# A change to a kernel

A Trainium2 kernel in Tile for eight cores. Each change is traced through the code before it is run; then its result is given, and at the end why.

## The inputs

From the reference program:

~~~python
kernel_name = 'mk_flamingo_gated_d1_seqx_r4_59e8da'
~~~

The reference program's inputs, by name, type and shape, before any split over the cores:

~~~text
x: bfloat16 [4, 512, 512]
fside_BxS2xS2_0: bfloat16 [4, 512, 512]
ctx_1024: bfloat16 [4, 512, 256]
g_xattn: bfloat16 [1]
g_ffn: bfloat16 [1]
L0_ffn_gate_w: bfloat16 [16, 512]
L0_ffn_w_gate: bfloat16 [16, 512, 352]
L0_ffn_w_up: bfloat16 [16, 512, 352]
L0_ffn_w_down: bfloat16 [16, 352, 512]
L0_ffn_ws_gate: bfloat16 [512, 704]
L0_ffn_ws_up: bfloat16 [512, 704]
L0_ffn_ws_down: bfloat16 [704, 512]
~~~

## The kernel

This version passes the check below.

~~~python
import concourse.bass as bass
from concourse import mybir
from concourse.libnrt import ArmIdentity, get_dma_mask_from_physical
F32 = mybir.dt.float32
BF = mybir.dt.bfloat16
F16 = mybir.dt.float16
I32 = mybir.dt.int32
U32 = mybir.dt.uint32
ALU = mybir.AluOpType
AF = mybir.ActivationFunctionType
AX = mybir.AxisListType
E = mybir.EngineType
GROUPS = [list(range(8))]
CORES = ("core_a", "core_b", "hbm")
PAIRS = ("core_a", "core_b")
EPS = 1e-6
LN_EPS = 1e-5
MAGIC = 1536.0
BIG = 2048.0
ROWS = 2304
MCH = [(0, 128), (128, 128), (256, 96)]
SCH = [(0, 128), (128, 128), (256, 128), (384, 128), (512, 128), (640, 64)]
def input_shard_spec():
    return {
        "x": (PAIRS, "hbm", None),
        "fside_BxS2xS2_0": (PAIRS, None, None),
        "ctx_1024": (PAIRS, None, None),
        "L0_ffn_w_gate": (CORES, None, None),
        "L0_ffn_w_up": (CORES, None, None),
        "L0_ffn_w_down": (CORES, None, None),
    }
def kernel(tc, ins, outs):
    nc = tc.nc
    V, S, G, T = nc.vector, nc.scalar, nc.gpsimd, nc.tensor
    x_in, w_in, dw_in = ins["x"], ins["fside_BxS2xS2_0"], ins["ctx_1024"]
    out = outs[0]
    phys = {ArmIdentity(k, n=128).logical: k for k in range(128)}
    def after(ins_, *events):
        for e in events:
            tc.add_manual_dep(
                ins_.ins, e.ins.name,
                mybir.DependencyInfo(mybir.DependencyClass.Sync, mybir.DependencyReason.DATA),
                reason="load order",
            )
        return ins_
    with (
        tc.sbuf_pool(name="const", bufs=1) as cp,
        tc.sbuf_pool(name="wts", bufs=1) as wp,
        tc.sbuf_pool(name="work", bufs=1) as sp,
        tc.sbuf_pool(name="rot", bufs=2) as rp,
        tc.psum_pool(name="ps", bufs=7) as pp,
        tc.psum_pool(name="fin", bufs=1) as fp,
        tc.manual_schedule(engines={E.PE, E.Activation, E.DVE, E.Pool, E.SP}),
    ):
        def st(shape, dt=F32, name=None, pool=None, **k):
            return (pool or sp).tile(shape, dt, name=name, **k)
        def ps(shape, dt=F32):
            return pp.tile(shape, dt, name="ps", tag="ps")
        def fl(t):
            return t[:].rearrange("p a b -> p (a b)")
        pid = nc.partition_id()
        x_sb = st([128, 2, 512], BF, "x_sb", wp)
        for j in range(2):
            nc.sync.dma_start(out=x_sb[:, j], in_=x_in[0, j * 128:(j + 1) * 128])
        w_sb = st([128, 4, 512], BF, "w_sb", wp)
        for c in range(2):
            nc.sync.dma_start(out=w_sb[:, 2 * c:2 * c + 2], in_=w_in[0, 256 * c:256 * c + 256].rearrange("(c p) d -> p c d", p=128))
        dw_sb = st([128, 4, 256], BF, "dw_sb", wp)
        gw_sb = st([16, 512], BF, "gw_sb", wp)
        nc.sync.dma_start(out=gw_sb[:], in_=ins["L0_ffn_gate_w"][:, :])
        gx_sb = st([128, 2], BF, "gx_sb", wp)
        nc.sync.dma_start(out=gx_sb[:, 0:1], in_=ins["g_xattn"][:].rearrange("(o k) -> o k", o=1).broadcast_to([128, 1]))
        nc.sync.dma_start(out=gx_sb[:, 1:2], in_=ins["g_ffn"][:].rearrange("(o k) -> o k", o=1).broadcast_to([128, 1]))
        par = pid % 2
        spp = nc.sync.partition_id()
        for o in range(2):
            at = ((spp + o) % 2) * 128
            nc.sync.dma_start(out=dw_sb[:, :, o * 128:o * 128 + 128], in_=dw_in[0].rearrange("(c p) i -> p c i", p=128)[:, :, bass.ds(at, 128)])
        xg = nc.dram_tensor("xg", [2560, 528], BF)
        yp = nc.dram_tensor("yp", [ROWS, 512], BF)
        e255d = nc.dram_tensor("e255d", [16, 512], BF)
        amx_all = st([128, 8, 8], F32, "amx_all")
        ama_all = st([128, 8, 3], F32, "ama_all")
        wq = st([128, 2, 514], F32, "wq")
        m_all = st([128, 8, 32], F16, "m_all")
        parts = [st([128, 8, 256], BF, f"parts{q}") for q in range(4)]
        fin_all = [st([128, 8, 256], BF, f"fin_all{q}") for q in range(4)]
        zero = st([128, 1056], BF, "zero", cp)
        V.memset(zero[:, 0:512], 0.0)
        lneps = st([128, 1], F32, "lneps", cp)
        V.memset(lneps[:], LN_EPS)
        warm = st([128, 1], F32, "warm", cp)
        def table(f):
            S.activation(warm[:], lneps[:], f)
        table(AF.Sqrt)
        iota_i = st([128, 128], I32, "iota_i", cp)
        G.iota(iota_i[:], pattern=[[1, 128]], base=0, channel_multiplier=0)
        col_i = st([128, 1], I32, "col_i", cp)
        G.iota(col_i[:], pattern=[[0, 1]], base=0, channel_multiplier=1)
        iota_f = st([128, 128], F32, "iota_f", cp)
        V.tensor_copy(iota_f[:], iota_i[:])
        col = st([128, 1], F32, "col", cp)
        V.tensor_copy(col[:], col_i[:])
        id32 = st([128, 128], F32, "id32", cp)
        V.tensor_scalar(out=id32[:], in0=iota_f[:], scalar1=col[:], scalar2=None, op0=ALU.is_equal)
        idb = st([128, 128], BF, "idb", cp)
        V.tensor_copy(idb[:], id32[:])
        id16 = st([128, 128], F16, "id16", cp)
        S.copy(id16[:], id32[:])
        hot = fp.tile([128, 512], F32, name="hot")
        def heat(n, cols=512):
            for _ in range(n):
                T.matmul(hot[:, 0:cols], zero[:, 0:128], zero[:, 0:cols], start=True, stop=True)
        heat(6)
        cc_ctx = tc.collective(
            replica_groups=GROUPS, sems=15,
            shared_outs=[amx_all[:], ama_all[:], wq[:], xg[:, :], m_all[:], e255d[:, :]]
            + [t[:] for t in parts] + [t[:] for t in fin_all],
        )
        with cc_ctx as cc:
            sems = cc.sems
            def send(i, dst, src, **kind):
                return cc.remote_dma_broadcast_einops(dst, src, remote_sem=sems[i], **kind)
            def bcast(i, dst, src, **kind):
                inc = send(i, dst, src, **kind)
                return cc.wait_inc(sems[i], inc, acquire=[dst])
            def stats(src, j, mv):
                b6 = rp.tile([128, 6], F32, name="b6")
                V.bn_stats(out=b6[:], in_=src)
                V.bn_aggr(out=mv[:, j], in_=b6[:])
            def rowbc(colt, n, b=None, lo=0):
                b = b or ps([128, n, 128])
                for c in range(n):
                    T.transpose(b[:, lo + c], colt[:, lo + c:lo + c + 1].broadcast_to([128, 128]), id32[:])
                return b
            utri = st([128, 128], F16, "utri", cp)
            G.tensor_scalar(out=utri[:], in0=iota_f[:], scalar1=col[:], scalar2=None, op0=ALU.is_gt)
            ones = st([128, 128], F16, "ones", cp)
            G.memset(ones[:], 1.0)
            nbig = st([128, 128], F16, "nbig", cp)
            G.tensor_scalar(out=nbig[:], in0=id32[:], scalar1=-BIG, scalar2=None, op0=ALU.mult)
            ut32 = st([32, 32], F16, "ut32", cp)
            G.tensor_copy(ut32[:], utri[0:32, 0:32])
            G.memset(ut32[0:16, 16:32], 0.0)
            vi = st([128, 16], I32, "vi", cp)
            G.iota(vi[:].rearrange("p (r j) -> p r j", j=2), pattern=[[128, 8], [1280, 2]], base=-1024, channel_multiplier=1)
            vc = st([128, 16], F32, "vc", cp)
            G.tensor_copy(vc[:], vi[:])
            di = st([128, 2], I32, "di", cp)
            G.iota(di[:], pattern=[[128, 2]], base=0, channel_multiplier=1)
            dump = st([128, 2], F32, "dump", cp)
            G.tensor_copy(dump[:], di[:])
            prevm = st([128, 64], F16, "prevm", cp)
            G.memset(prevm[:], 0.0)
            for r in range(1, 8):
                G.memset(prevm[:, r * 8:r * 8 + r], 1.0)
            iotaL = st([128, 128, 16], F16, "iotaL", cp)
            def iota_part(i):
                G.tensor_scalar(out=iotaL[:, 32 * i:32 * i + 32], in0=iota_i[:, 32 * i:32 * i + 32].unsqueeze(2).broadcast_to([128, 32, 16]), scalar1=-BIG, scalar2=None, op0=ALU.add)
            iota_part(0)
            iota_part(1)
            mv = st([128, 2, 2], F32, "mv")
            sd = st([128, 2], F32, "sd")
            rs = st([128, 2], F32, "rs")
            xn = st([128, 2, 512], F32, "xn")
            ax = st([128, 2, 512], F32, "ax")
            aw = st([128, 4, 512], BF, "aw")
            amx = st([128, 2, 4], F32, "amx")
            for j in range(2):
                stats(x_sb[:, j], j, mv)
                S.activation(sd[:, j:j + 1], mv[:, j, 1:2], AF.Sqrt, bias=lneps[:])
            pT = []
            for j in range(2):
                V.reciprocal(rs[:, j:j + 1], sd[:, j:j + 1])
                V.tensor_scalar(out=xn[:, j], in0=x_sb[:, j], scalar1=mv[:, j, 0:1], scalar2=rs[:, j:j + 1], op0=ALU.subtract, op1=ALU.mult)
                p = ps([128, 4, 128])
                for c in range(4):
                    T.transpose(p[:, c], xn[:, j, c * 128:(c + 1) * 128], id32[:])
                pT.append(p)
            heat(4)
            for c in range(2):
                S.activation(aw[:, 2 * c:2 * c + 2], w_sb[:, 2 * c:2 * c + 2], AF.Abs)
            ta = st([128, 2, 512], BF, "ta")
            V.tensor_tensor(out=ta[:, 0], in0=aw[:, 0], in1=aw[:, 1], op=ALU.max)
            V.tensor_reduce(out=amx[:, 0], in_=pT[0][:], axis=AX.X, op=ALU.max, apply_absolute_value=True)
            V.tensor_reduce(out=amx[:, 1], in_=pT[1][:], axis=AX.X, op=ALU.max, apply_absolute_value=True)
            got1 = bcast(0, amx_all[:], fl(amx), repeat="R p f -> S p R f")
            G.memset(zero[:, 512:1056], 0.0)
            iota_part(2)
            for j in range(2):
                S.activation(ax[:, j], xn[:, j], AF.Abs)
            t1w = st([128, 512], BF, "t1w")
            V.tensor_tensor(out=ta[:, 1], in0=aw[:, 2], in1=aw[:, 3], op=ALU.max)
            V.tensor_tensor(out=t1w[:], in0=ta[:, 0], in1=ta[:, 1], op=ALU.max)
            def colmax_t(t, n):
                p = ps([128, n, 128], BF)
                for c in range(n):
                    T.transpose(p[:, c], t[:, c * 128:(c + 1) * 128], idb[:])
                return p
            def colmax(p, n, name):
                m = st([128, n], F32, name + "m")
                V.tensor_reduce(out=m[:], in_=p[:], axis=AX.X, op=ALU.max, apply_absolute_value=True)
                m1 = st([128, n], F32, name + "m1")
                V.tensor_scalar(out=m1[:], in0=m[:], scalar1=EPS, scalar2=None, op0=ALU.max)
                r = st([128, n], F32, name + "r")
                V.reciprocal(r[:], m1[:])
                return r
            gwc = st([16, 512], F32, "gwc", cp)
            gsum = st([16, 1], F32, "gsum", cp)
            gmean = st([16, 1], F32, "gmean", cp)
            gwT = st([128, 4, 16], F32, "gwT", cp)
            cp_ = colmax_t(t1w, 4)
            gjunk = st([16, 512], BF, "gjunk", cp)
            S.activation(gjunk[:], gw_sb[:], AF.Copy, accum_out=gsum[:])
            wr = colmax(cp_, 4, "cw")
            dwT = st([128, 2, 512], BF, "dwT")
            dp = ps([128, 2, 512], BF)
            for o in range(2):
                for c in range(4):
                    T.transpose(dp[:, o, c * 128:(c + 1) * 128], dw_sb[:, c, o * 128:(o + 1) * 128], idb[:])
            S.copy(dwT[:], dp[:])
            heat(6)
            cdm = st([128, 2], F32, "cdm")
            def cd_max(o):
                V.tensor_reduce(out=cdm[:, o:o + 1], in_=dwT[:, o], axis=AX.X, op=ALU.max, apply_absolute_value=True)
            wsg = st([128, 4, 704], BF, "wsg", wp)
            nc.sync.dma_start(out=wsg[:], in_=ins["L0_ffn_ws_gate"].rearrange("(c p) i -> p c i", p=128))
            wsu = st([128, 4, 704], BF, "wsu", wp)
            after(nc.sync.dma_start(out=wsu[:], in_=ins["L0_ffn_ws_up"].rearrange("(c p) i -> p c i", p=128)), got1)
            wg, wu, wd = [], [], []
            def load_expert(k, got=None):
                a = st([128, 4, 352], BF, f"wg{k}", wp)
                ld = nc.sync.dma_start(out=a[:], in_=ins["L0_ffn_w_gate"][k].rearrange("(c p) i -> p c i", p=128))
                if got is not None:
                    after(ld, got)
                b = st([128, 4, 352], BF, f"wu{k}", wp)
                nc.sync.dma_start(out=b[:], in_=ins["L0_ffn_w_up"][k].rearrange("(c p) i -> p c i", p=128))
                c = st([128, 3, 512], BF, f"wd{k}", wp)
                nc.sync.dma_start(out=c[:, 0:2], in_=ins["L0_ffn_w_down"][k, 0:256].rearrange("(c p) h -> p c h", p=128))
                nc.sync.dma_start(out=c[0:96, 2], in_=ins["L0_ffn_w_down"][k, 256:352])
                wg.append(a); wu.append(b); wd.append(c)
            load_expert(0)
            nc.sync.dma_start(out=xg[1024:1280].rearrange("(p j) d -> p (j d)", j=2), in_=zero[:])
            def smooth(mx, n, wr, name):
                pm = st([128, n], F32, name + "pm")
                V.tensor_reduce(out=pm[:], in_=mx, axis=AX.XY, op=ALU.max)
                q = st([128, n], F32, name + "q")
                V.scalar_tensor_tensor(out=q[:], in0=pm[:], scalar=EPS, in1=wr[:], op0=ALU.max, op1=ALU.mult)
                s = st([128, n], F32, name + "s")
                S.activation(s[:], q[:], AF.Sqrt)
                s2 = st([128, n], F32, name + "s2")
                V.tensor_scalar(out=s2[:], in0=s[:], scalar1=EPS, scalar2=None, op0=ALU.max)
                r = st([128, n], F32, name + "r")
                V.reciprocal(r[:], s2[:])
                return s2, r
            s1, r1 = smooth(amx_all[:, bass.ds((pid // 2) * 2, 2)].rearrange("p r (j c) -> p c r j", c=4), 4, wr, "sm1")
            cd_max(0)
            sb = rowbc(s1, 4)
            sb2 = rowbc(s1, 4)
            rb = rowbc(r1, 4)
            heat(6)
            sbS = st([128, 512], F32, "sbS")
            rbS = st([128, 512], F32, "rbS")
            def scales(rm, sc, inv):
                V.tensor_scalar(out=sc, in0=rm, scalar1=EPS, scalar2=1.0 / 127.0, op0=ALU.max, op1=ALU.mult)
                V.reciprocal(inv, sc)
            def rowmax(mag, row, acc, n):
                junk = rp.tile([128, n], BF, name=f"junk{n}")
                V.tensor_tensor_reduce(out=junk[:], in0=mag, in1=row, scale=1.0, scalar=0.0, op0=ALU.mult, op1=ALU.max, accum_out=acc)
            def quant(src, inv, nk, eng=None):
                q = rp.tile([128, nk * 128], F16, name=f"q{nk}{eng is V}")
                if eng is V:
                    V.tensor_scalar(out=q[:], in0=src, scalar1=inv, scalar2=MAGIC, op0=ALU.mult, op1=ALU.add)
                else:
                    S.activation(q[:], src, AF.Copy, scale=inv, bias=MAGIC)
                p = ps([128, nk, 128], F16)
                for k in range(nk):
                    T.transpose(p[:, k], q[:, k * 128:(k + 1) * 128], id16[:])
                return p
            def evac(eng, dst, p):
                if eng is S:
                    S.activation(dst, p[:], AF.Copy, bias=-MAGIC)
                else:
                    V.tensor_scalar(out=dst, in0=p[:], scalar1=-MAGIC, scalar2=None, op0=ALU.add)
            ws = st([128, 2, 512], F32, "ws")
            xs = st([128, 2, 512], F32, "xs")
            wm = st([128, 2], F32, "wm")
            xm = st([128, 2], F32, "xm")
            winv = st([128, 2], F32, "winv")
            xsc = st([128, 2], F32, "xsc")
            xinv = st([128, 2], F32, "xinv")
            xqT = st([128, 4, 256], BF, "xqT")
            scales_of = lambda o: wq[:, o, 512:514]
            ints_of = lambda o: wq[:, o, 0:512].bitcast(BF).rearrange("p (k e) -> p k e", k=4)
            wsc = scales_of(0)
            w1_ = lambda t, c: t[:, c:c + 1]
            wqs = lambda i: ints_of(0)[:, :, i * 128:(i + 1) * 128]
            xq = lambda j: xqT[:, :, j * 128:(j + 1) * 128]
            def mine(t, i):
                return t[:, bass.ds(par + 2 * i, 1)].rearrange("p o d -> p (o d)")
            def w_max(i):
                rowmax(mine(aw, i), fl(sb), w1_(wm, i), 512)
            def x_max(j):
                rowmax(ax[:, j], fl(rb), w1_(xm, j), 512)
            def sc_(rm, sc):
                V.tensor_scalar(out=sc, in0=rm, scalar1=EPS, scalar2=1.0 / 127.0, op0=ALU.max, op1=ALU.mult)
            S.copy(sbS[:], fl(sb2))
            S.copy(rbS[:], fl(rb))
            G.tensor_tensor(out=ws[:, 1], in0=mine(w_sb, 1), in1=sbS[:], op=ALU.mult)
            G.tensor_tensor(out=xs[:, 0], in0=xn[:, 0], in1=rbS[:], op=ALU.mult)
            w_max(0)
            V.tensor_tensor(out=ws[:, 0], in0=mine(w_sb, 0), in1=fl(sb), op=ALU.mult)
            sc_(w1_(wm, 0), w1_(wsc, 0))
            w_max(1)
            V.reciprocal(w1_(winv, 0), w1_(wsc, 0))
            sc_(w1_(wm, 1), w1_(wsc, 1))
            x_max(0)
            V.reciprocal(w1_(winv, 1), w1_(wsc, 1))
            x_max(1)
            V.tensor_tensor(out=xs[:, 1], in0=xn[:, 1], in1=rbS[:], op=ALU.mult)
            sc_(xm[:], xsc[:])
            p0 = quant(ws[:, 0], w1_(winv, 0), 4)
            heat(1)
            p1 = quant(ws[:, 1], w1_(winv, 1), 4)
            heat(2)
            evac(S, wqs(0), p0)
            V.reciprocal(xinv[:], xsc[:])
            evac(S, wqs(1), p1)
            for arm in tc.SwitchCoreId([E.Pool], n=128):
                me = arm.logical % 8
                to = ArmIdentity(phys[arm.logical - me + (me ^ 1)], n=128).pa
                mask = get_dma_mask_from_physical(arm.pa.phys, to.phys)
                back = get_dma_mask_from_physical(to.phys, arm.pa.phys)
                cc.remote_dma(wq[:, 1], wq[:, 0], remote_sem=sems[4], pid=to.pnc, routing_id=to.rid, dma_engine_mask=mask)
                gotp = cc.wait_inc(sems[4], bin(back).count("1"), acquire=[wq[:, 1]])
            xscb_p = rowbc(xsc, 2)
            xscb = st([128, 256], F32, "xscb")
            px1 = quant(xs[:, 1], w1_(xinv, 1), 4, V)
            heat(1)
            px0 = quant(xs[:, 0], w1_(xinv, 0), 4)
            heat(1)
            S.copy(xscb[:], fl(xscb_p))
            table(AF.Silu)
            tg = st([128, 2], F32, "tg", cp)
            S.activation(tg[:], gx_sb[:], AF.Tanh)
            evac(V, xq(1), px1)
            evac(V, xq(0), px0)
            cd_max(1)
            cdm1 = st([128, 2], F32, "cdm1")
            V.tensor_scalar(out=cdm1[:], in0=cdm[:], scalar1=EPS, scalar2=None, op0=ALU.max)
            dr = st([128, 2], F32, "dr")
            V.reciprocal(dr[:], cdm1[:])
            iota_part(3)
            G.tensor_scalar(out=gmean[:], in0=gsum[:], scalar1=1.0 / 512.0, scalar2=None, op0=ALU.mult)
            G.tensor_scalar(out=gwc[:], in0=gw_sb[:], scalar1=gmean[:], scalar2=None, op0=ALU.subtract)
            aT = st([128, 2, 256], F32, "aT")
            ama = st([128, 3], F32, "ama")
            hs = st([128, 2, 2, 256], F32, "hs")
            sg = st([128, 2, 256], F32, "sg")
            hp = {}
            for o in range(2):
                for i in range(2):
                    hp[o, i] = ps([128, 256])
                    for k in range(4):
                        T.matmul(hp[o, i][:], ints_of(o)[:, k, i * 128:(i + 1) * 128], xqT[:, k], start=(k == 0), stop=(k == 3))
            def hid(o, i):
                V.scalar_tensor_tensor(out=hs[:, o, i], in0=hp[o, i][:], scalar=w1_(scales_of(o), i), in1=xscb[:], op0=ALU.mult, op1=ALU.mult)
                if i == 0:
                    S.activation(sg[:, o], hs[:, o, 0], AF.Silu)
            def unit(o):
                V.tensor_tensor(out=aT[:, o], in0=sg[:, o], in1=hs[:, o, 1], op=ALU.mult)
            def unit_max(o):
                V.tensor_reduce(out=ama[:, o:o + 1], in_=aT[:, o], axis=AX.X, op=ALU.max, apply_absolute_value=True)
            hid(0, 0)
            hid(0, 1)
            unit(0)
            hid(1, 0)
            unit_max(0)
            S.copy(ama[:, 2:3], ama[:, 0:1])
            hid(1, 1)
            unit(1)
            unit_max(1)
            pg = ps([128, 4, 16])
            for c in range(4):
                T.transpose(pg[:, c], gwc[:, c * 128:(c + 1) * 128], id32[0:16, 0:16])
            got2 = bcast(1, ama_all[:], ama[:], repeat="R p f -> S p R f")
            xT = xs[:].rearrange("p j (c q) -> p j c q", c=4)
            pxT = []
            for j in range(2):
                p = ps([128, 4, 128], BF)
                for c in range(4):
                    T.transpose(p[:, c], x_sb[:, j, c * 128:(c + 1) * 128], idb[:])
                pxT.append(p)
            S.copy(xT[:, 0], pxT[0][:])
            table(AF.Sqrt)
            S.copy(gwT[:], pg[:])
            S.copy(xT[:, 1], pxT[1][:])
            lgx_p = ps([128, 2, 16])
            def logits_x(j):
                for c in range(4):
                    T.matmul(lgx_p[:, j], xT[:, j, c], gwT[:, c], start=(c == 0), stop=(c == 3))
            heat(9)
            logits_x(0)
            heat(3)
            fl2 = st([128, 2], F32, "fl2")
            V.scalar_tensor_tensor(out=fl2[:], in0=ama[:, 0:2], scalar=EPS, in1=dr[:], op0=ALU.max, op1=ALU.mult)
            V.tensor_scalar(out=fl2[:], in0=fl2[:], scalar1=EPS * EPS, scalar2=None, op0=ALU.max)
            load_expert(1, gotp)
            wsd = st([128, 6, 512], BF, "wsd", wp)
            after(nc.sync.dma_start(out=wsd[:, 0:5], in_=ins["L0_ffn_ws_down"][0:640].rearrange("(c p) h -> p c h", p=128)), got2)
            nc.sync.dma_start(out=wsd[0:64, 5], in_=ins["L0_ffn_ws_down"][640:704])
            yz = yp[:, :].rearrange("(q p j) d -> p q (j d)", p=128, j=2)
            def zero_rows(q0, q1):
                return nc.sync.dma_start(out=yz[:, q0:q1], in_=zero[:, 0:1024].unsqueeze(1).broadcast_to([128, q1 - q0, 1024]))
            zero_rows(0, 5)
            pair = (pid // 2) * 2 + (pid + 1) % 2
            q3 = st([128, 2], F32, "q3")
            for c in range(2):
                V.tensor_scalar(out=q3[:, c:c + 1], in0=ama_all[:, bass.ds(pair, 1), 1 + c], scalar1=dr[:, c:c + 1], scalar2=fl2[:, c:c + 1], op0=ALU.mult, op1=ALU.max)
            s3 = st([128, 2], F32, "s3")
            S.activation(s3[:], q3[:], AF.Sqrt)
            r3 = st([128, 2], F32, "r3")
            V.reciprocal(r3[:], s3[:])
            asT = st([128, 2, 256], F32, "asT")
            dm = st([128, 4], F32, "dm")
            am = st([128, 2], F32, "am")
            dsc = st([128, 4], F32, "dsc")
            dinv = st([128, 4], F32, "dinv")
            asc = st([128, 2], F32, "asc")
            ainv = st([128, 2], F32, "ainv")
            dst = st([128, 4], F32, "dst")
            dqT = st([128, 2, 512], BF, "dqT")
            aqT = st([128, 2, 256], BF, "aqT")
            def ds_mul(eng, o, half):
                cs = slice(256 * half, 256 * half + 256)
                if eng is S:
                    S.activation(ws[:, o, cs], dwT[:, o, cs], AF.Copy, scale=s3[:, o:o + 1])
                else:
                    V.tensor_scalar(out=ws[:, o, cs], in0=dwT[:, o, cs], scalar1=s3[:, o:o + 1], scalar2=None, op0=ALU.mult)
            def rows(src, b):
                p = ps([128, 2, 256])
                for c in range(2):
                    for o in range(2):
                        T.transpose(p[:, c, o * 128:(o + 1) * 128], src[:, o, 256 * b + c * 128:256 * b + c * 128 + 128], id32[:])
                return p
            qd = st([128, 4, 256], F16, "qd")
            q32 = ws[:].rearrange("p a (b c) -> p (a b) c", b=2)
            def quant_pair(p, inv, dst_, engs, ev, at=None):
                q = [rp.tile([128, 256], F16, name=f"qd{engs[c] is V}")[:] if at is None else qd[:, at + c] for c in range(2)]
                t = ps([128, 2, 256], F16)
                for c in range(2):
                    if engs[c] is V:
                        V.tensor_scalar(out=q[c], in0=p[:, c], scalar1=w1_(inv, c), scalar2=MAGIC, op0=ALU.mult, op1=ALU.add)
                    else:
                        S.activation(q[c], p[:, c], AF.Copy, scale=w1_(inv, c), bias=MAGIC)
                    for k in range(2):
                        T.transpose(t[:, k, c * 128:(c + 1) * 128], q[c][:, k * 128:(k + 1) * 128], id16[:])
                    heat(1, 256)
                return t
            def ints32(eng, c):
                eng.tensor_scalar(out=q32[:, c], in0=qd[:, c], scalar1=-MAGIC, scalar2=None, op0=ALU.add)
            def row_max(p, m):
                V.tensor_reduce(out=m, in_=p[:], axis=AX.X, op=ALU.max, apply_absolute_value=True)
            ds_mul(S, 0, 0)
            ds_mul(V, 1, 0)
            for o in range(2):
                V.tensor_scalar(out=asT[:, o], in0=aT[:, o], scalar1=r3[:, o:o + 1], scalar2=None, op0=ALU.mult)
            ds_mul(S, 0, 1)
            ds_mul(S, 1, 1)
            pd0 = rows(ws, 0)
            pa0 = rows(asT, 0)
            pd1 = rows(ws, 1)
            logits_x(1)
            lgx = st([128, 2, 16], F32, "lgx")
            S.copy(lgx[:], lgx_p[:])
            row_max(pd0, dm[:, 0:2])
            row_max(pa0, am[:])
            sc_(dm[:, 0:2], dsc[:, 0:2])
            sc_(am[:], asc[:])
            V.reciprocal(dinv[:, 0:2], dsc[:, 0:2])
            V.reciprocal(ainv[:], asc[:])
            row_max(pd1, dm[:, 2:4])
            te0 = quant_pair(pd0, dinv[:, 0:2], dqT[:, :, 0:256], (S, S), V, 0)
            ints32(G, 0)
            ints32(G, 1)
            te1 = quant_pair(pa0, ainv, aqT[:], (S, V), V)
            sc_(dm[:, 2:4], dsc[:, 2:4])
            evac(V, dqT[:, :, 0:256], te0)
            V.reciprocal(dinv[:, 2:4], dsc[:, 2:4])
            V.tensor_scalar(out=dst[:], in0=dsc[:], scalar1=tg[:, 0:1], scalar2=None, op0=ALU.mult)
            dscb_p = rowbc(dst, 4)
            dscb = st([128, 512], F32, "dscb")
            gs_ = st([128, 4, 16], F32, "gs_")
            V.tensor_tensor(out=gs_[:], in0=gwT[:], in1=dst[:].unsqueeze(2).broadcast_to([128, 4, 16]), op=ALU.mult)
            te2 = quant_pair(pd1, dinv[:, 2:4], dqT[:, :, 256:512], (S, S), V, 2)
            ints32(G, 2)
            evac(V, aqT[:], te1)
            ints32(V, 3)
            evac(V, dqT[:, :, 256:512], te2)
            aq32 = asT
            S.copy(dscb[:], fl(dscb_p))
            evac(S, aq32[:], te1)
            gp = ps([128, 2, 16])
            for c in range(4):
                for k in range(2):
                    T.matmul(gp[:, k], q32[:, c, k * 128:(k + 1) * 128], gs_[:, c], start=(c == 0 and k == 0), stop=(c == 3 and k == 1))
            gq = st([128, 2, 16], F32, "gq")
            V.tensor_copy(gq[:], gp[:])
            x1 = st([128, 2, 512], F32, "x1")
            m8 = st([128, 2, 8], F32, "m8")
            i8 = st([128, 2, 8], U32, "i8")
            mv2 = st([128, 2, 2], F32, "mv2")
            sd2 = st([128, 2], F32, "sd2")
            rs2 = st([128, 2], F32, "rs2")
            nb = st([128, 2], F32, "nb")
            nrs = st([128, 2], F32, "nrs")
            xb = st([128, 2, 512], BF, "xb")
            t1 = st([128, 2, 512], F32, "t1")
            yp_ = []
            lg2 = None
            for j in range(2):
                y = ps([128, 512])
                for k in range(2):
                    T.matmul(y[:], aqT[:, k, j * 128:(j + 1) * 128], dqT[:, k], start=(k == 0), stop=(k == 1))
                yp_.append(y)
            lg2 = ps([128, 2, 16])
            for j in range(2):
                for k in range(2):
                    T.matmul(lg2[:, j], aq32[:, k, j * 128:(j + 1) * 128], gq[:, k], start=(k == 0), stop=(k == 1))
            hiT = st([128, 4, 256], BF, "hiT")
            o12 = st([128, 2, 2, 16], F32, "o12")
            own = st([128, 2, 16], F16, "own")
            lg = st([128, 2, 16], F32, "lg")
            b6 = st([128, 6], F32, "b6x")
            S.activation(t1[:, 1], yp_[1][:], AF.Copy, scale=asc[:, 1:2])
            G.tensor_tensor(out=t1[:, 1], in0=t1[:, 1], in1=dscb[:], op=ALU.mult)
            V.scalar_tensor_tensor(out=t1[:, 0], in0=yp_[0][:], scalar=asc[:, 0:1], in1=dscb[:], op0=ALU.mult, op1=ALU.mult)
            for j in range(2):
                V.scalar_tensor_tensor(out=lg[:, j], in0=lg2[:, j], scalar=asc[:, j:j + 1], in1=lgx[:, j], op0=ALU.mult, op1=ALU.add)
            V.tensor_tensor(out=x1[:, 0], in0=t1[:, 0], in1=x_sb[:, 0], op=ALU.add)
            for j in range(2):
                V.max(out=m8[:, j], in_=lg[:, j])
            V.bn_stats(out=b6[:], in_=x1[:, 0])
            for j in range(2):
                V.max_index(out=i8[:, j], in_max=m8[:, j], in_values=lg[:, j])
            V.bn_aggr(out=mv2[:, 0], in_=b6[:])
            for e in range(2):
                V.tensor_tensor(out=o12[:, e], in0=iota_f[:, 0:16].unsqueeze(1).broadcast_to([128, 2, 16]), in1=i8[:, :, e:e + 1].broadcast_to([128, 2, 16]), op=ALU.is_equal)
            V.tensor_tensor(out=own[:], in0=o12[:, 0], in1=o12[:, 1], op=ALU.add)
            bcast(2, m_all[:], fl(own), repeat="R p f -> S p R f")
            G.tensor_tensor(out=x1[:, 1], in0=t1[:, 1], in1=x_sb[:, 1], op=ALU.add)
            heat(6)
            z = st([128, 2], F32, "z")
            e2 = st([128, 2, 2], F32, "e2")
            def gather_x(j):
                return send(3, xg[1280 * j:1280 * j + 1024, 0:512].rearrange("(r p) d -> r p d", r=8), xb[:, j], repeat="R p f -> S R p f", local_sem=sems[14])
            S.activation(sd2[:, 0:1], mv2[:, 0, 1:2], AF.Sqrt, bias=lneps[:])
            V.reciprocal(rs2[:, 0:1], sd2[:, 0:1])
            V.tensor_scalar(out=xb[:, 0], in0=x1[:, 0], scalar1=mv2[:, 0, 0:1], scalar2=rs2[:, 0:1], op0=ALU.subtract, op1=ALU.mult)
            inc = gather_x(0)
            stats(x1[:, 1], 1, mv2)
            S.activation(sd2[:, 1:2], mv2[:, 1, 1:2], AF.Sqrt, bias=lneps[:])
            V.reciprocal(rs2[:, 1:2], sd2[:, 1:2])
            table(AF.Exp)
            V.tensor_scalar(out=xb[:, 1], in0=x1[:, 1], scalar1=mv2[:, 1, 0:1], scalar2=rs2[:, 1:2], op0=ALU.subtract, op1=ALU.mult)
            V.tensor_scalar(out=nrs[:], in0=rs2[:], scalar1=-1.0, scalar2=None, op0=ALU.mult)
            inc += gather_x(1)
            V.tensor_tensor(out=nb[:], in0=m8[:, :, 0], in1=nrs[:], op=ALU.mult)
            for j in range(2):
                p = ps([128, 4, 128], BF)
                for c in range(4):
                    T.transpose(p[:, c], xb[:, j, c * 128:(c + 1) * 128], idb[:])
                V.tensor_copy(hiT[:, :, j * 128:(j + 1) * 128], p[:])
                heat(2)
            for j in range(2):
                ex = rp.tile([128, 16], F32, name="ex")
                S.activation(ex[:], lg[:, j], AF.Exp, bias=nb[:, j:j + 1], scale=rs2[:, j:j + 1], accum_out=z[:, j:j + 1])
                S.activation(e2[:, j], m8[:, j, 0:2], AF.Exp, bias=nb[:, j:j + 1], scale=rs2[:, j:j + 1])
            table(AF.Silu)
            rz = st([128, 2], F32, "rz")
            V.reciprocal(rz[:], z[:])
            ew = st([128, 2, 2], F32, "ew")
            w12 = st([128, 2, 2, 16], F32, "w12")
            wown = st([128, 2, 16], F16, "wown")
            V.tensor_tensor(out=ew[:], in0=e2[:], in1=rz[:].unsqueeze(2).broadcast_to([128, 2, 2]), op=ALU.mult)
            for e in range(2):
                V.tensor_tensor(out=w12[:, e], in0=o12[:, e], in1=ew[:, :, e:e + 1].broadcast_to([128, 2, 16]), op=ALU.mult)
            V.tensor_tensor(out=wown[:], in0=w12[:, 0], in1=w12[:, 1], op=ALU.add)
            inc += send(3, xg[:, 512:528].rearrange("(j q) d -> j q d", j=2)[:, 0:1024].rearrange("j (r p) d -> r p j d", r=8), wown[:].bitcast(BF), repeat="R p j f -> S R p j f")
            aS = st([128, 6, 256], BF, "aS")
            def up_mm(wt, xT, o, n):
                p = ps([128, 256])
                for k in range(4):
                    T.matmul(p[0:n], wt[:, k, o:o + n], xT[:, k], start=(k == 0), stop=(k == 3))
                return p
            def up_act(dst, pgt, put, n):
                gs = rp.tile([128, 256], F32, name="gs")
                S.activation(gs[0:n], pgt[0:n], AF.Silu)
                V.tensor_tensor(out=dst, in0=gs[0:n], in1=put[0:n], op=ALU.mult)
            def up_piece(wt_g, wt_u, xT, dst, o, n):
                up_act(dst, up_mm(wt_g, xT, o, n), up_mm(wt_u, xT, o, n), n)
            def shared(m):
                o, n = SCH[m]
                up_piece(wsg, wsu, hiT, aS[0:n, m], o, n)
            Mk = st([128, 2, 16], F16, "Mk")
            V.tensor_copy(Mk[:].rearrange("p k (r j) -> p k r j", j=2),
                          m_all[:].rearrange("p r (j e) -> p r j e", j=2)[:, :, :, bass.ds(pid * 2, 2)].rearrange("p r j k -> p k r j"))
            Mkf = fl(Mk)
            pcnt = ps([32, 1])
            T.matmul(pcnt[:], Mkf, ones[:, 0:1], start=True, stop=True)
            cnt = st([32, 1], F16, "cnt")
            V.tensor_copy(cnt[:], pcnt[:])
            pos = ps([128, 2, 16])
            T.matmul(fl(pos), utri[:], Mkf, start=True, stop=False)
            T.matmul(fl(pos), nbig[:], Mkf, start=False, stop=False)
            T.matmul(fl(pos), cnt[:].broadcast_to([32, 128]), ut32[:], start=False, stop=True)
            sg0 = up_mm(wsg, hiT, 0, 128)
            su0 = up_mm(wsu, hiT, 0, 128)
            heat(1)
            ge = st([128, 2, 16], F32, "ge")
            V.tensor_scalar(out=ge[:], in0=pos[:], scalar1=128.0 - BIG, scalar2=None, op0=ALU.is_ge)
            lo = st([128, 2, 16], F16, "lo")
            V.scalar_tensor_tensor(out=lo[:], in0=ge[:], scalar=-128.0, in1=pos[:], op0=ALU.mult, op1=ALU.add)
            R = st([128, 2, 16, 2], F16, "R")
            G.tensor_tensor(out=R[:, :, :, 1], in0=vc[:].unsqueeze(1).broadcast_to([128, 2, 16]), in1=ge[:], op=ALU.mult)
            G.tensor_tensor(out=R[:, :, :, 0], in0=vc[:].unsqueeze(1).broadcast_to([128, 2, 16]), in1=R[:, :, :, 1], op=ALU.subtract)
            L = st([128, 2, 128, 16], F16, "L")
            idx = st([128, 2, 2], U32, "idx")
            row = st([128, 2, 2], U32, "row")
            spare = st([128, 2, 2], F32, "spare")
            xe = st([128, 2, 2, 528], BF, "xe")
            cc.wait_inc(sems[3], inc, acquire=[xg[:, :]])
            pi = [ps([128, 32, 2]) for k in range(2)]
            def slots(k, i):
                V.tensor_tensor(out=L[:, k, :, i:i + 8], in0=iotaL[:, :, i:i + 8], in1=lo[:, k, i:i + 8].unsqueeze(1).broadcast_to([128, 128, 8]), op=ALU.is_equal)
            last_gather = [None]
            def gather(k):
                for i in range(16):
                    T.matmul(pi[k][:], L[:, k, :, i], R[:, k, i].unsqueeze(1).broadcast_to([128, 32, 2]), start=(i == 0), stop=(i == 15))
                V.tensor_scalar(out=idx[:, k], in0=pi[k][:, 0], scalar1=1024.0, scalar2=None, op0=ALU.add)
                for hh in range(2):
                    last_gather[0] = G.indirect_dma_start(out=xe[:, k, hh], out_offset=None, in_=xg[:, :],
                                         in_offset=bass.IndirectOffsetOnAxis(ap=idx[:, k, hh:hh + 1], axis=0))
            slots(0, 0)
            slots(0, 8)
            slots(1, 0)
            gather(0)
            slots(1, 8)
            up_act(aS[:, 0], sg0, su0, 128)
            sg1 = up_mm(wsg, hiT, 128, 128)
            gather(1)
            after(zero_rows(5, 9), last_gather[0])
            up_act(aS[:, 1], sg1, up_mm(wsu, hiT, 128, 128), 128)
            shared(2)
            xeT = st([128, 2, 4, 256], BF, "xeT")
            aE = st([128, 2, 3, 256], BF, "aE")
            eo = st([128, 2, 2, 512], BF, "eo")
            e255 = st([128, 2, 512], BF, "e255")
            wsl = st([128, 2, 2], F32, "wsl")
            def turn(k, hh, eng):
                p = ps([128, 4, 128], BF)
                for c in range(4):
                    T.transpose(p[:, c], xe[:, k, hh, c * 128:(c + 1) * 128], idb[:])
                if eng is S:
                    S.copy(xeT[:, k, :, hh * 128:(hh + 1) * 128], p[:])
                else:
                    V.tensor_copy(xeT[:, k, :, hh * 128:(hh + 1) * 128], p[:])
            def slot_w(k):
                V.tensor_copy(wsl[:, k], xe[:, k, :, bass.ds(pid * 2 + 512 + k, 1)].bitcast(F16))
            def gate_up(k, m):
                o, n = MCH[m]
                up_piece(wg[k], wu[k], xeT[:, k], aE[0:n, k, m], o, n)
            def down_e(k, hh):
                p = ps([128, 512])
                for m, (o, n) in enumerate(MCH):
                    T.matmul(p[:], aE[0:n, k, m, hh * 128:(hh + 1) * 128], wd[k][0:n, m], start=(m == 0), stop=(m == 2))
                if hh:
                    S.activation(eo[:, k, 1], p[:], AF.Copy, scale=wsl[:, k, 1:2])
                else:
                    V.tensor_scalar(out=eo[:, k, 0], in0=p[:], scalar1=wsl[:, k, 0:1], scalar2=None, op0=ALU.mult)
                return p
            def scatter(k):
                prev = None
                for hh in (1, 0):
                    sc = G.indirect_dma_start(out=yp[:, :], out_offset=bass.IndirectOffsetOnAxis(ap=row[:, k, hh:hh + 1], axis=0),
                                              in_=eo[:, k, hh], in_offset=None, **({"compute_op": ALU.add} if k == 1 else {}))
                    if prev is not None:
                        tc.declare_no_dep(sc.ins, prev.ins, reason="rows of one expert are distinct")
                    prev = sc
            def half_mm(p, wt, o, n, hh):
                t = slice(hh * 128, hh * 128 + 128)
                for k in range(4):
                    T.matmul(p[0:n, t], wt[:, k, o:o + n], xeT[:, 0, k, t], start=(k == 0), stop=(k == 3))
            early = [(ps([128, 256]), ps([128, 256])) for m in range(2)]
            turn(0, 0, V)
            half_mm(early[0][0], wg[0], *MCH[0], 0)
            turn(0, 1, V)
            half_mm(early[0][1], wu[0], *MCH[0], 0)
            half_mm(early[1][0], wg[0], *MCH[1], 0)
            half_mm(early[1][1], wu[0], *MCH[1], 0)
            slot_w(0)
            for m in range(2):
                for p, wt in zip(early[m], (wg[0], wu[0])):
                    half_mm(p, wt, *MCH[m], 1)
                up_act(aE[:, 0, m], *early[m], 128)
            turn(1, 0, S)
            turn(1, 1, V)
            gate_up(0, 2)
            slot_w(1)
            gate_up(1, 0)
            for k in range(2):
                V.scalar_tensor_tensor(out=spare[:, k], in0=pi[k][:, 0], scalar=0.0, in1=dump[:], op0=ALU.is_equal, op1=ALU.mult)
                V.scalar_tensor_tensor(out=row[:, k], in0=pi[k][:, 0], scalar=1024.0, in1=spare[:, k], op0=ALU.add, op1=ALU.add)
            pA = down_e(0, 1)
            down_e(0, 0)
            scatter(0)
            gate_up(1, 1)
            gate_up(1, 2)
            S.copy(e255[96:128, 0], pA[96:128])
            pB = {(hh, c): ps([128, 256]) for hh in (1, 0) for c in range(2)}
            for hh, m in ((1, 0), (1, 1), (0, 0), (1, 2), (0, 1), (0, 2)):
                o, n = MCH[m]
                for c in range(2):
                    T.matmul(pB[hh, c][:], aE[0:n, 1, m, hh * 128:(hh + 1) * 128], wd[1][0:n, m, c * 256:(c + 1) * 256], start=(m == 0), stop=(m == 2))
            for hh in (1, 0):
                S.activation(eo[:, 1, hh, 0:256], pB[hh, 0][:], AF.Copy, scale=wsl[:, 1, hh:hh + 1])
                V.tensor_scalar(out=eo[:, 1, hh, 256:512], in0=pB[hh, 1][:], scalar1=wsl[:, 1, hh:hh + 1], scalar2=None, op0=ALU.mult)
            for c in range(2):
                S.copy(e255[96:128, 1, c * 256:(c + 1) * 256], pB[1, c][96:128])
            scatter(1)
            Mm = st([128, 8, 32], F16, "Mm")
            V.tensor_tensor(out=Mm[:], in0=m_all[:], in1=prevm[:, bass.ds(pid * 8, 8)].unsqueeze(2).broadcast_to([128, 8, 32]), op=ALU.mult)
            ms = st([128, 16], F32, "ms")
            V.tensor_reduce(out=ms[:], in_=Mm[:].rearrange("p r (j e) -> p e r j", j=2), axis=AX.XY, op=ALU.add)
            msh = st([128, 16], F16, "msh")
            V.tensor_copy(msh[:], ms[:])
            for m in (3, 4, 5):
                shared(m)
            pe = ps([128, 2, 16])
            for j in range(2):
                T.matmul(pe[:, j], ones[:], msh[:], start=True, stop=False)
                if j == 1:
                    T.matmul(pe[:, j], ones[:], own[:, 0], start=False, stop=False)
                T.matmul(pe[:, j], utri[:], own[:, j], start=False, stop=True)
            wvb = st([128, 2, 16], BF, "wvb")
            V.scalar_tensor_tensor(out=wvb[:], in0=pe[:], scalar=256.0, in1=wown[:], op0=ALU.is_ge, op1=ALU.mult)
            wvT = st([16, 2, 128], BF, "wvT")
            inc5 = send(5, e255d[:, :].rearrange("(r k) d -> r (k d)", k=2).unsqueeze(0), e255[127:128].rearrange("p k d -> p (k d)"), repeat="R p f -> S p R f")
            quarters = [(j, h) for j in range(2) for h in range(2)]
            def exchange(q):
                j, h = quarters[q]
                return send(6 + q, parts[q][:], yp[1280 * j:1280 * j + 1024, 256 * h:256 * h + 256], rearrange="R (S p) f -> S p R f", local_sem=sems[14])
            inc6 = [exchange(q) for q in range(3)] + [None]
            cc.wait_inc(sems[5], inc5, acquire=[e255d[:, :]])
            e255s = st([16, 512], BF, "e255s")
            nc.sync.dma_start(out=e255s[:], in_=e255d[:, :])
            fin = [ps([128, 256]) for q in range(4)]
            def down(q):
                j, h = quarters[q]
                cs = slice(256 * h, 256 * h + 256)
                for m, (o, n) in enumerate(SCH):
                    T.matmul(fin[q][:], aS[0:n, m, j * 128:(j + 1) * 128], wsd[0:n, m, cs], start=(m == 0), stop=False)
            def late(q):
                j, h = quarters[q]
                T.matmul(fin[q][:], wvT[:, j], e255s[:, 256 * h:256 * h + 256], start=False, stop=False)
            down(0)
            pv = ps([16, 2, 128], BF)
            for j in range(2):
                T.transpose(pv[:, j], wvb[:, j], idb[:])
            V.tensor_copy(wvT[:], pv[:])
            down(1)
            down(2)
            for q in range(3):
                late(q)
            def combine(q):
                j, h = quarters[q]
                cc.wait_inc(sems[6 + q], inc6[q], acquire=[parts[q][:]])
                for r in range(8):
                    T.matmul(fin[q][:], idb[:], parts[q][:, r], start=False, stop=(r == 7))
                V.scalar_tensor_tensor(out=fin_all[q][:, 0], in0=fin[q][:], scalar=tg[:, 1:2], in1=x1[:, j, 256 * h:256 * h + 256], op0=ALU.mult, op1=ALU.add)
            def deliver(qs, then=None):
                for arm in tc.SwitchCoreId([E.Pool, E.SP], n=128):
                    me = arm.logical % 8
                    base = arm.logical - me
                    dst0 = ArmIdentity(phys[base], n=128).pa
                    if then is not None and not me:
                        inc6[then] = exchange(then)
                    for q in qs:
                        j, h = quarters[q]
                        if me:
                            mask = get_dma_mask_from_physical(arm.pa.phys, dst0.phys)
                            cc.remote_dma(fin_all[q][:, me], fin_all[q][:, 0], remote_sem=sems[10 + q], pid=dst0.pnc, routing_id=dst0.rid, dma_engine_mask=mask)
                        else:
                            tot = sum(bin(get_dma_mask_from_physical(ArmIdentity(phys[base + i], n=128).pa.phys, arm.pa.phys)).count("1") for i in range(1, 8))
                            cc.wait_inc(sems[10 + q], tot, acquire=[fin_all[q][:]])
                            nc.sync.dma_start(out=out[:].rearrange("b (r j p) d -> j p (b r) d", r=2, j=2)[j, :, :, 256 * h:256 * h + 256], in_=fin_all[q][:])
                    if then is not None and me:
                        inc6[then] = exchange(then)
            combine(0)
            deliver([0], then=3)
            combine(1)
            down(3)
            late(3)
            combine(2)
            combine(3)
            deliver([1, 2, 3])
            cc.wait_inc(sems[14], 6 * G.remote_dma_broadcast_local_sem_inc, acquire_for_writing=[yp[:, :], xb[:]], block_collective=True)
~~~

## The check

Each version is built for the chip and then run in the instruction-level simulator with its race detector on. The run must end, and the outputs must be finite and agree with the reference within bounds. A version can fail by a data race, a semaphore race, a deadlock, NaN or inf, wrong values, a read of memory that it has not written, or a refusal by the build. The simulator fills memory that was never written with NaN and refuses most reads of bytes that still belong to an earlier tile. Tile gives a tile its slot at its first write; tiles of one tag take their slots in the order in which the code first writes them, while other ready work may be reordered; a deadlock over slots is found when the kernel is built.

## Change 1, to the kernel above

~~~diff
--- before.py
+++ after.py
@@ -401,7 +401,6 @@
                     T.matmul(lgx_p[:, j], xT[:, j, c], gwT[:, c], start=(c == 0), stop=(c == 3))
             heat(9)
             logits_x(0)
-            heat(3)
             fl2 = st([128, 2], F32, "fl2")
             V.scalar_tensor_tensor(out=fl2[:], in0=ama[:, 0:2], scalar=EPS, in1=dr[:], op0=ALU.max, op1=ALU.mult)
             V.tensor_scalar(out=fl2[:], in0=fl2[:], scalar1=EPS * EPS, scalar2=None, op0=ALU.max)
@@ -472,7 +471,6 @@
             pd1 = rows(ws, 1)
             logits_x(1)
             lgx = st([128, 2, 16], F32, "lgx")
-            S.copy(lgx[:], lgx_p[:])
             row_max(pd0, dm[:, 0:2])
             row_max(pa0, am[:])
             sc_(dm[:, 0:2], dsc[:, 0:2])
@@ -484,28 +482,35 @@
             ints32(G, 0)
             ints32(G, 1)
             te1 = quant_pair(pa0, ainv, aqT[:], (S, V), V)
+            S.copy(lgx[:], lgx_p[:])
+            gs_ = st([128, 4, 16], F32, "gs_")
+            gp = ps([128, 2, 16])
+            gq = st([128, 2, 16], F32, "gq")
+            def down_scale(h):
+                cs = slice(2 * h, 2 * h + 2)
+                V.tensor_scalar(out=dst[:, cs], in0=dsc[:, cs], scalar1=tg[:, 0:1], scalar2=None, op0=ALU.mult)
+                V.tensor_tensor(out=gs_[:, cs], in0=gwT[:, cs], in1=dst[:, cs].unsqueeze(2).broadcast_to([128, 2, 16]), op=ALU.mult)
+            def router_down(c):
+                for k in range(2):
+                    T.matmul(gp[:, k], q32[:, c, k * 128:(k + 1) * 128], gs_[:, c], start=(c == 0 and k == 0), stop=(c == 3 and k == 1))
             sc_(dm[:, 2:4], dsc[:, 2:4])
+            down_scale(0)
+            V.reciprocal(dinv[:, 2:4], dsc[:, 2:4])
             evac(V, dqT[:, :, 0:256], te0)
-            V.reciprocal(dinv[:, 2:4], dsc[:, 2:4])
-            V.tensor_scalar(out=dst[:], in0=dsc[:], scalar1=tg[:, 0:1], scalar2=None, op0=ALU.mult)
+            router_down(0)
+            router_down(1)
+            down_scale(1)
             dscb_p = rowbc(dst, 4)
             dscb = st([128, 512], F32, "dscb")
-            gs_ = st([128, 4, 16], F32, "gs_")
-            V.tensor_tensor(out=gs_[:], in0=gwT[:], in1=dst[:].unsqueeze(2).broadcast_to([128, 4, 16]), op=ALU.mult)
             te2 = quant_pair(pd1, dinv[:, 2:4], dqT[:, :, 256:512], (S, S), V, 2)
-            ints32(G, 2)
             evac(V, aqT[:], te1)
+            ints32(V, 2)
             ints32(V, 3)
             evac(V, dqT[:, :, 256:512], te2)
             aq32 = asT
             S.copy(dscb[:], fl(dscb_p))
             evac(S, aq32[:], te1)
-            gp = ps([128, 2, 16])
-            for c in range(4):
-                for k in range(2):
-                    T.matmul(gp[:, k], q32[:, c, k * 128:(k + 1) * 128], gs_[:, c], start=(c == 0 and k == 0), stop=(c == 3 and k == 1))
-            gq = st([128, 2, 16], F32, "gq")
-            V.tensor_copy(gq[:], gp[:])
+            router_down(2)
             x1 = st([128, 2, 512], F32, "x1")
             m8 = st([128, 2, 8], F32, "m8")
             i8 = st([128, 2, 8], U32, "i8")
@@ -523,6 +528,8 @@
                 for k in range(2):
                     T.matmul(y[:], aqT[:, k, j * 128:(j + 1) * 128], dqT[:, k], start=(k == 0), stop=(k == 1))
                 yp_.append(y)
+                if j == 0:
+                    router_down(3)
             lg2 = ps([128, 2, 16])
             for j in range(2):
                 for k in range(2):
@@ -535,20 +542,20 @@
             S.activation(t1[:, 1], yp_[1][:], AF.Copy, scale=asc[:, 1:2])
             G.tensor_tensor(out=t1[:, 1], in0=t1[:, 1], in1=dscb[:], op=ALU.mult)
             V.scalar_tensor_tensor(out=t1[:, 0], in0=yp_[0][:], scalar=asc[:, 0:1], in1=dscb[:], op0=ALU.mult, op1=ALU.mult)
+            V.tensor_copy(gq[:], gp[:])
+            V.tensor_tensor(out=x1[:, 0], in0=t1[:, 0], in1=x_sb[:, 0], op=ALU.add)
+            V.bn_stats(out=b6[:], in_=x1[:, 0])
             for j in range(2):
                 V.scalar_tensor_tensor(out=lg[:, j], in0=lg2[:, j], scalar=asc[:, j:j + 1], in1=lgx[:, j], op0=ALU.mult, op1=ALU.add)
-            V.tensor_tensor(out=x1[:, 0], in0=t1[:, 0], in1=x_sb[:, 0], op=ALU.add)
+            V.bn_aggr(out=mv2[:, 0], in_=b6[:])
             for j in range(2):
                 V.max(out=m8[:, j], in_=lg[:, j])
-            V.bn_stats(out=b6[:], in_=x1[:, 0])
             for j in range(2):
                 V.max_index(out=i8[:, j], in_max=m8[:, j], in_values=lg[:, j])
-            V.bn_aggr(out=mv2[:, 0], in_=b6[:])
             for e in range(2):
                 V.tensor_tensor(out=o12[:, e], in0=iota_f[:, 0:16].unsqueeze(1).broadcast_to([128, 2, 16]), in1=i8[:, :, e:e + 1].broadcast_to([128, 2, 16]), op=ALU.is_equal)
             V.tensor_tensor(out=own[:], in0=o12[:, 0], in1=o12[:, 1], op=ALU.add)
             bcast(2, m_all[:], fl(own), repeat="R p f -> S p R f")
-            G.tensor_tensor(out=x1[:, 1], in0=t1[:, 1], in1=x_sb[:, 1], op=ALU.add)
             heat(6)
             z = st([128, 2], F32, "z")
             e2 = st([128, 2, 2], F32, "e2")
@@ -558,6 +565,7 @@
             V.reciprocal(rs2[:, 0:1], sd2[:, 0:1])
             V.tensor_scalar(out=xb[:, 0], in0=x1[:, 0], scalar1=mv2[:, 0, 0:1], scalar2=rs2[:, 0:1], op0=ALU.subtract, op1=ALU.mult)
             inc = gather_x(0)
+            V.tensor_tensor(out=x1[:, 1], in0=t1[:, 1], in1=x_sb[:, 1], op=ALU.add)
             stats(x1[:, 1], 1, mv2)
             S.activation(sd2[:, 1:2], mv2[:, 1, 1:2], AF.Sqrt, bias=lneps[:])
             V.reciprocal(rs2[:, 1:2], sd2[:, 1:2])
~~~

### Trace

1. The diff, hunk by hunk.
 - Hunk 1 drops `heat(3)`, which writes only `hot`.
 - Hunk 2 removes `S.copy(lgx[:], lgx_p[:])` from before `row_max(pd0, ...)`.
 - Hunk 3 puts that copy after `te1`, and allocates `gs_`, `gp` (tag `ps`) and `gq` there. It splits the scaling into `down_scale(h)` and the router product into `router_down(c)`, and moves the reciprocal ahead of `evac(V, ..., te0)`. It moves `ints32` for chunk 2 from G to V, and drops the old gp loop together with `V.tensor_copy(gq[:], gp[:])`.
 - Hunk 4 puts `router_down(3)` after the first `y`.
 - Hunk 5 puts `V.tensor_copy(gq[:], gp[:])` after the `t1[:, 0]` line, reorders `x1`, `bn_stats`, `lg` and `bn_aggr`, and drops the G add into `x1[:, 1]`.
 - Hunk 6 makes that add on V after `gather_x(0)`.

2. `heat(3)`: its matmuls carry no semaphore lines of their own and no later line reads `hot`. The dropped instructions supply no data.

3. Does the later `lgx` copy starve the seven `ps` slots? From `lgx_p` onward, first writes come in the order `lgx_p`, `pd0`, `pa0`, `pd1`, `te0`, `te1`, `gp`, which makes seven live at most, once `pg` and the two `pxT` tiles have gone. Those three are read by S copies ahead of all this (`xT[:, 0]`, `gwT`, `xT[:, 1]`). The eighth, `dscb_p`, needs a free slot. `lgx_p` is freed by `S.copy(lgx...)`, which stands on S after the quantisation of `pd0` chunks 0 and 1 and of `pa0` chunk 0. Those S instructions need `dinv`, `ainv`, `pd0` and `pa0`, none of which depends on `dscb_p`. `te2` can then take the slot of `pd0`, read by V's `row_max` and by S. `y0` can take that of `pa0`, and `y1` that of `pd1`, whose S readers feed `te2`. `lg2` can take that of `te0`, freed by `evac(V, dqT[:, :, 0:256], te0)`. No slot cycle appears.

4. Do the split scalings cover every column? `down_scale(0)` gives `cs` = 0:2 and `down_scale(1)` gives 2:4. `dsc[:, 0:2]` is written by the first `sc_`, and `dsc[:, 2:4]` by the `sc_` directly before `down_scale(0)`. `gwT` is [128, 4, 16], so `gwT[:, cs]` is [128, 2, 16] and matches the broadcast of `dst[:, cs]`. `rowbc(dst, 4)` follows both halves, so all four columns exist by then.

5. Does the interleaved accumulation in `gp` survive? `start` holds only for c=0, k=0, and `stop` only for c=3, k=1. The Trainium skill's PSUM page says that a first matmul clears the written bits of the whole 2 KiB bank in its quadrants, and that later ones without it overwrite where the bit is clear and add where it is set. `gp[:, 0]` starts; `gp[:, 1]` at c=0 finds clear bits and overwrites; c=1, 2 and 3 add. Between them come `dscb_p`, `te2` and `y0`, which are other live tiles of a pool padded to banks, so their clears hit other banks. The sums hold.

6. Chunk order of `q32`: chunk c is `ws[:, c//2, 256*(c%2):...]`. Chunks 0 and 1 are written by `ints32(G, 0)` and `ints32(G, 1)` before `router_down(0)` and `router_down(1)`. Chunks 2 and 3 are written by V after the S writes of `qd[:, 2]` and `qd[:, 3]` in `te2`, and `router_down(2)` and `(3)` follow in the code. The old contents of `ws` were read by the transposes of `pd0` and `pd1`, issued earlier and tracked as accesses to the same tile. V reads and writes SBUF here with `tensor_scalar`, which is legal.

7. `gq`: who writes it before its first read? After the change the lines stand in this order:
 `gq = st([128, 2, 16], F32, "gq")`, with no write;
 `router_down(2)`;
 the `y` loop, with `router_down(3)` at j=0;
 `lg2 = ps([128, 2, 16])` and `T.matmul(lg2[:, j], aq32[:, k, j * 128:(j + 1) * 128], gq[:, k], start=(k == 0), stop=(k == 1))`;
 the `S.activation` into `t1[:, 1]`, the G multiply, the V line for `t1[:, 0]`;
 only then `V.tensor_copy(gq[:], gp[:])`.
 The context between hunks 4 and 5 leaves the `lg2` loop in place, ahead of the copy. The old copy before the loop is a removed line, and no other line writes `gq`.

8. Could dependency tracking turn this into a read after the copy? Dependencies come from accesses in program order. At j=0, k=0 the matmul reads `gq[:, 0]` with an empty write history, so no read-after-write edge exists. The later copy gets a write-after-read edge on the four matmuls (j, k = 0,0; 0,1; 1,0; 1,1), which fixes the wrong order. The schedule is manual with PE and DVE both listed, so nothing printed moves the copy ahead.

9. What do the bytes of `gq` hold at that read? Tile `gq` has its own name in `work` with `bufs=1`, and it gets its slot only at its first write, which lies behind the read. Nothing has filled those 128 bytes per partition. The PE read therefore meets never-written memory. If the value were let through, NaN would enter `lg2`, then `lg`, `m8` and the router, but the read comes first.

10. The remaining places. `bn_stats` of `x1[:, 0]` follows its add, and `bn_aggr` follows before b6 is reused; `stats` uses a rotating `b6`. The V add into `x1[:, 1]` reads `t1[:, 1]`, written by S and then G, and precedes `stats(x1[:, 1], 1, mv2)`. `x1[:, 1]` has no earlier reader, and `lgx` is still written before the `lg` lines.

11. Forecast: slots, accumulation flags and the moved adds close. The read of `gq` by the `lg2` matmuls ahead of its only write occurs on every schedule and is met before any value can reach an output. A refusal on unwritten memory is the first expected failure; NaN downstream, or a builder complaint over the slotless tile, is the lesser alternative.

Verdict before the run: it reads memory that it has not written, or goes out of bounds (chance of passing: 3 in 100).

### Result

The version read memory that it had not written, or went out of bounds.

~~~text
concourse.bass_interp.WorkerFailure: Worker process crashed during simulation: 1 (exit code 1), 2 (exit code 1), 3 (exit code 1), 4 (exit code 1), 5 (exit code 1), 6 (exit code 1), 7 (exit code 1), 8 (exit code 1)
Worker 1 raised RuntimeError: Attempt to read data for sbuf tensor gq_835 (id: 123) accessed memory that's uninitialized
(The other workers' errors are in this exception's `raised`, and on stderr.)
~~~

## Trying a fix

Steps 7 and 9 found it: the message's uninitialized `gq_835` is tile `gq`, read by the `lg2` matmuls before `V.tensor_copy(gq[:], gp[:])`. The copy belongs after `router_down(3)` completes `gp` and before the `lg2` loop, keeping the change's split product.

~~~diff
--- before.py
+++ after.py
@@ -531,4 +531,5 @@
                 if j == 0:
                     router_down(3)
+            V.tensor_copy(gq[:], gp[:])
             lg2 = ps([128, 2, 16])
             for j in range(2):
@@ -543,5 +544,4 @@
             G.tensor_tensor(out=t1[:, 1], in0=t1[:, 1], in1=dscb[:], op=ALU.mult)
             V.scalar_tensor_tensor(out=t1[:, 0], in0=yp_[0][:], scalar=asc[:, 0:1], in1=dscb[:], op0=ALU.mult, op1=ALU.mult)
-            V.tensor_copy(gq[:], gp[:])
             V.tensor_tensor(out=x1[:, 0], in0=t1[:, 0], in1=x_sb[:, 0], op=ALU.add)
             V.bn_stats(out=b6[:], in_=x1[:, 0])
~~~

The copy now follows all eight `gp` matmuls and precedes all four reads of `gq`. On V it stands after the evacuations that feed `y`, so PE and V do not wait on each other in a circle. Seven `ps` slots suffice, since `lg2` can take the slot of `te0`, already evacuated. A second fault hidden by the early stop remains the main risk; the later reorderings show none. Chance of passing: 90 in 100.

The patched version passed the check.

The pass confirms that one copy of `gq`, placed between the finished `gp` and the `lg2` loop, is enough; the patched version was not run on a chip. The patch cures the fault and keeps the split product. It gives up the copy's place behind the `t1[:, 0]` line, which now stands after it on V. Inside the `j == 0` branch, directly after `router_down(3)`, the copy would also precede every read.

## Why change 1 failed

The deciding rule is the check's: most reads of never-written memory are refused, the `lg2` matmuls' read of `gq` among them. Dependencies follow the accesses in code order, so a write that stands below a read can only be ordered behind it. Before the change, the copy stood above the `y` and `lg2` loops, and that gave the matmuls their data edge.

On hardware, which was not run, TensorE would multiply by whatever bytes lie in that slot, so `lg2`, `lg` and the choice of experts could be wrong.

The trace in hindsight. Step 7 decided it by listing the lines in order, including the `lg2` loop that the diff leaves in place. Step 8 ruled out an edge that could rescue the order, and step 9 put the read before any NaN could spread.

Step 9's byte count holds: 2 × 16 fp32 values are 128 bytes per partition. Step 3's count of seven live `ps` tiles also holds; `hot` does not enter it, because it lies in the pool `fp`, named `fin`.

The first result settles step 11's doubt: the read was refused in simulation, not by the builder. The pass of the patched version agrees with the steps that found slots, flags and the moved adds in order.

To carry over. When a change moves the only write of a tile further down, find every reader of that tile between the old place and the new one, including readers in lines the diff does not touch.
